# Semaphore ordering in a four-layer GNN kernel: GRU scratch column, Pool marker op in the scatter loop, layer-norm completion wait and the handoff between the two propagation passes

A Trainium2 kernel in raw Bass, reviewed for correctness before it was run.

## The reference

~~~python
import numpy as np
import jax
import jax.numpy as jnp
def _softmax(x, axis=-1):
    return jax.nn.softmax(x, axis=axis)
def _gelu(x):
    return jax.nn.gelu(x, approximate=True)
def _silu(x):
    return jax.nn.silu(x)
def _sigmoid(x):
    return jax.nn.sigmoid(x)
def _layernorm(x, axis=-1, eps=1e-05):
    m = jnp.mean(x, axis=axis, keepdims=True)
    v = jnp.var(x, axis=axis, keepdims=True)
    return (x - m) / jnp.sqrt(v + eps)
def _scatter_add(tgt, idx, src, axis=0):
    return tgt.at[idx].add(src)
def _segment_sum(src, seg, n):
    return jax.ops.segment_sum(src, seg, n)
kernel_name = 'mk_gnn_resnorm_d4_gnn_r32_523c3a'
def setup_inputs(seed: int=0):
    np.random.seed(seed)
    _w = jnp.asarray
    def _rec_inputs():
        import jax
        import jax.numpy as jnp
        _gk = jax.random.key(seed)
        x = -0.0008691 + 1 * jax.random.normal(jax.random.fold_in(_gk, 1), (3125, 128), jnp.float32)
        _s = jax.random.randint(jax.random.fold_in(_gk, 2), (25000,), 0, 3125, jnp.int32)
        _d = jax.random.randint(jax.random.fold_in(_gk, 3), (25000,), 0, 3125, jnp.int32)
        _loop = jnp.arange(3125, dtype=jnp.int32)
        src = jnp.concatenate([_s, _d, _loop])
        dst = jnp.concatenate([_d, _s, _loop])
        _o = jnp.argsort(dst, stable=True)
        src = src[_o]
        dst = dst[_o]
        edge_attr_128 = 5.93493e-05 + 1.00006 * jax.random.normal(jax.random.fold_in(_gk, 11), (53125, 128), jnp.float32)
        edge_type_2 = jax.random.randint(jax.random.fold_in(_gk, 13), (53125,), 0, 2, jnp.int32)
        edge_type_9 = jax.random.randint(jax.random.fold_in(_gk, 14), (53125,), 0, 9, jnp.int32)
        return (x, src, dst, edge_attr_128, edge_type_2, edge_type_9)
    x, src, dst, edge_attr_128, edge_type_2, edge_type_9 = _rec_inputs()
    def _L0_gnn_setup():
        import jax, jax.numpy as jnp
        import numpy as np
        N_NODES = 10000
        N_EDGES = 20000
        D = 128
        MEM = 128
        def _gru_step(x_t, w_ih, w_hh, b_ih, b_hh):
            H = x_t.shape[-1]
            gi = x_t @ w_ih.T + b_ih
            gh = jnp.broadcast_to(b_hh, gi.shape)
            i_r, i_z, i_n = (gi[:, :H], gi[:, H:2 * H], gi[:, 2 * H:])
            h_r, h_z, h_n = (gh[:, :H], gh[:, H:2 * H], gh[:, 2 * H:])
            r = jax.nn.sigmoid(i_r + h_r)
            z = jax.nn.sigmoid(i_z + h_z)
            n = jnp.tanh(i_n + r * h_n)
            return (1.0 - z) * n
        key = jax.random.key(seed)
        ks = jax.random.split(key, 10)
        s = 1.0 / np.sqrt(MEM)
        return {'x': jax.random.normal(ks[0], (N_NODES, D), dtype=jnp.float32), 'edge_index': jax.random.randint(ks[1], (2, N_EDGES), 0, N_NODES, dtype=jnp.int64), 'memory': jax.random.normal(ks[2], (1, MEM), dtype=jnp.float32), 'gru_w_ih': jax.random.uniform(ks[3], (3 * MEM, MEM), jnp.float32, -s, s), 'gru_w_hh': jax.random.uniform(ks[4], (3 * MEM, MEM), jnp.float32, -s, s), 'gru_b_ih': jax.random.uniform(ks[5], (3 * MEM,), jnp.float32, -s, s), 'gru_b_hh': jax.random.uniform(ks[6], (3 * MEM,), jnp.float32, -s, s), 'wt_w': jax.random.uniform(ks[7], (D * D, MEM), jnp.float32, -s, s), 'wt_b': jax.random.uniform(ks[8], (D * D,), jnp.float32, -s, s), 'lin_b': jax.random.uniform(ks[9], (D,), jnp.float32, -s, s)}
    _L0_gnn_all = _L0_gnn_setup()
    _L0_gnn_in = {k: v for k, v in _L0_gnn_all.items() if k in ('memory', 'gru_w_ih', 'gru_w_hh', 'gru_b_ih', 'gru_b_hh', 'wt_w', 'wt_b', 'lin_b')}
    del _L0_gnn_all
    def _L1_gnn_setup():
        import jax, jax.numpy as jnp
        import numpy as np
        IN_DIM = 128
        OUT_DIM = 128
        N_NODES = 10000
        N_EDGES = 20000
        key = jax.random.key(seed)
        ks = jax.random.split(key, 9)
        X = jax.random.normal(ks[0], (N_NODES, IN_DIM), dtype=jnp.float32)
        edge_index = jax.random.randint(ks[1], (2, N_EDGES), 0, N_NODES, dtype=jnp.int64)
        edge_types = jax.random.randint(ks[2], (N_EDGES,), 0, 2, dtype=jnp.int64)
        s = 1.0 / np.sqrt(IN_DIM)
        W_data = jax.random.uniform(ks[3], (OUT_DIM, IN_DIM), minval=-s, maxval=s, dtype=jnp.float32)
        b_data = jax.random.uniform(ks[4], (OUT_DIM,), minval=-s, maxval=s, dtype=jnp.float32)
        W_control = jax.random.uniform(ks[5], (OUT_DIM, IN_DIM), minval=-s, maxval=s, dtype=jnp.float32)
        b_control = jax.random.uniform(ks[6], (OUT_DIM,), minval=-s, maxval=s, dtype=jnp.float32)
        W_self = jax.random.uniform(ks[7], (OUT_DIM, IN_DIM), minval=-s, maxval=s, dtype=jnp.float32)
        b_self = jax.random.uniform(ks[8], (OUT_DIM,), minval=-s, maxval=s, dtype=jnp.float32)
        return {'X': X, 'edge_index': edge_index, 'edge_types': edge_types, 'W_data': W_data, 'b_data': b_data, 'W_control': W_control, 'b_control': b_control, 'W_self': W_self, 'b_self': b_self}
    _L1_gnn_all = _L1_gnn_setup()
    _L1_gnn_in = {k: v for k, v in _L1_gnn_all.items() if k in ('W_data', 'b_data', 'W_control', 'b_control', 'W_self', 'b_self')}
    del _L1_gnn_all
    def _L2_gnn_setup():
        import jax, jax.numpy as jnp
        import numpy as np
        N_NODES = 50000
        N_EDGES = 18750
        D = 128
        NUM_LAYERS = 2
        ALPHA = 0.5
        def _l2norm(v, axis):
            n = jnp.sqrt(jnp.sum(v * v, axis=axis, keepdims=True))
            return v / jnp.maximum(n, 1e-12)
        key = jax.random.key(seed)
        k1, k2, k3, k4 = jax.random.split(key, 4)
        x = jax.random.normal(k1, (N_NODES, D), dtype=jnp.float32)
        edge_index = jax.random.randint(k2, (2, N_EDGES), 0, N_NODES, dtype=jnp.int64)
        edge_attr = jax.random.normal(k3, (N_EDGES, D), dtype=jnp.float32)
        question_emb = jax.random.normal(k4, (1, D), dtype=jnp.float32)
        return {'x': x, 'edge_index': edge_index, 'edge_attr': edge_attr, 'question_emb': question_emb}
    _L2_gnn_all = _L2_gnn_setup()
    _L2_gnn_in = {k: v for k, v in _L2_gnn_all.items() if k in ('question_emb',)}
    del _L2_gnn_all
    def _L3_gnn_setup():
        import jax, jax.numpy as jnp
        import numpy as np
        NUM_EDGE_TYPES = 8
        HIDDEN = 128
        N_NODES = 50000
        N_EDGES = 18750
        def _gru_cell(x, h, W_ih, W_hh, b_ih, b_hh):
            H = h.shape[-1]
            gi = x @ W_ih.T + b_ih
            gh = h @ W_hh.T + b_hh
            i_r, i_z, i_n = (gi[:, :H], gi[:, H:2 * H], gi[:, 2 * H:])
            h_r, h_z, h_n = (gh[:, :H], gh[:, H:2 * H], gh[:, 2 * H:])
            r = jax.nn.sigmoid(i_r + h_r)
            z = jax.nn.sigmoid(i_z + h_z)
            n = jnp.tanh(i_n + r * h_n)
            return (1.0 - z) * n + z * h
        key = jax.random.key(seed)
        ks = jax.random.split(key, 10)
        H = HIDDEN
        h = jax.random.normal(ks[0], (N_NODES, H), dtype=jnp.float32)
        edge_index = jax.random.randint(ks[1], (2, N_EDGES), 0, N_NODES, dtype=jnp.int32)
        edge_type = jax.random.randint(ks[2], (N_EDGES,), 0, NUM_EDGE_TYPES + 1, dtype=jnp.int32)
        s = 1.0 / np.sqrt(H)
        W_msg = jax.random.uniform(ks[3], (H, H), jnp.float32, -s, s)
        b_msg = jax.random.uniform(ks[4], (H,), jnp.float32, -s, s)
        edge_embed = jax.random.normal(ks[5], (NUM_EDGE_TYPES + 1, H), dtype=jnp.float32)
        W_ih = jax.random.uniform(ks[6], (3 * H, H), jnp.float32, -s, s)
        W_hh = jax.random.uniform(ks[7], (3 * H, H), jnp.float32, -s, s)
        b_ih = jax.random.uniform(ks[8], (3 * H,), jnp.float32, -s, s)
        b_hh = jax.random.uniform(ks[9], (3 * H,), jnp.float32, -s, s)
        return {'h': h, 'edge_index': edge_index, 'edge_type': edge_type, 'num_nodes': N_NODES, 'W_msg': W_msg, 'b_msg': b_msg, 'edge_embed': edge_embed, 'W_ih': W_ih, 'W_hh': W_hh, 'b_ih': b_ih, 'b_hh': b_hh}
    _L3_gnn_all = _L3_gnn_setup()
    _L3_gnn_in = {k: v for k, v in _L3_gnn_all.items() if k in ('W_msg', 'b_msg', 'edge_embed', 'W_ih', 'W_hh', 'b_ih', 'b_hh')}
    del _L3_gnn_all
    return {'x': x, 'src': src, 'dst': dst, 'edge_attr_128': edge_attr_128, 'edge_type_2': edge_type_2, 'edge_type_9': edge_type_9, 'L0_gnn_memory': _L0_gnn_in['memory'], 'L0_gnn_gru_w_ih': _L0_gnn_in['gru_w_ih'], 'L0_gnn_gru_w_hh': _L0_gnn_in['gru_w_hh'], 'L0_gnn_gru_b_ih': _L0_gnn_in['gru_b_ih'], 'L0_gnn_gru_b_hh': _L0_gnn_in['gru_b_hh'], 'L0_gnn_wt_w': _L0_gnn_in['wt_w'], 'L0_gnn_wt_b': _L0_gnn_in['wt_b'], 'L0_gnn_lin_b': _L0_gnn_in['lin_b'], 'L1_gnn_W_data': _L1_gnn_in['W_data'], 'L1_gnn_b_data': _L1_gnn_in['b_data'], 'L1_gnn_W_control': _L1_gnn_in['W_control'], 'L1_gnn_b_control': _L1_gnn_in['b_control'], 'L1_gnn_W_self': _L1_gnn_in['W_self'], 'L1_gnn_b_self': _L1_gnn_in['b_self'], 'L2_gnn_question_emb': _L2_gnn_in['question_emb'], 'L3_gnn_W_msg': _L3_gnn_in['W_msg'], 'L3_gnn_b_msg': _L3_gnn_in['b_msg'], 'L3_gnn_edge_embed': _L3_gnn_in['edge_embed'], 'L3_gnn_W_ih': _L3_gnn_in['W_ih'], 'L3_gnn_W_hh': _L3_gnn_in['W_hh'], 'L3_gnn_b_ih': _L3_gnn_in['b_ih'], 'L3_gnn_b_hh': _L3_gnn_in['b_hh']}
def reference(x, src, dst, edge_attr_128, edge_type_2, edge_type_9, L0_gnn_memory, L0_gnn_gru_w_ih, L0_gnn_gru_w_hh, L0_gnn_gru_b_ih, L0_gnn_gru_b_hh, L0_gnn_wt_w, L0_gnn_wt_b, L0_gnn_lin_b, L1_gnn_W_data, L1_gnn_b_data, L1_gnn_W_control, L1_gnn_b_control, L1_gnn_W_self, L1_gnn_b_self, L2_gnn_question_emb, L3_gnn_W_msg, L3_gnn_b_msg, L3_gnn_edge_embed, L3_gnn_W_ih, L3_gnn_W_hh, L3_gnn_b_ih, L3_gnn_b_hh):
    import jax
    import jax.numpy as jnp
    def _L0_gnn_ref(x, edge_index, memory, gru_w_ih, gru_w_hh, gru_b_ih, gru_b_hh, wt_w, wt_b, lin_b):
        import jax, jax.numpy as jnp
        import numpy as np
        N_NODES = 10000
        N_EDGES = 20000
        D = 128
        MEM = 128
        def _gru_step(x_t, w_ih, w_hh, b_ih, b_hh):
            H = x_t.shape[-1]
            gi = x_t @ w_ih.T + b_ih
            gh = jnp.broadcast_to(b_hh, gi.shape)
            i_r, i_z, i_n = (gi[:, :H], gi[:, H:2 * H], gi[:, 2 * H:])
            h_r, h_z, h_n = (gh[:, :H], gh[:, H:2 * H], gh[:, 2 * H:])
            r = jax.nn.sigmoid(i_r + h_r)
            z = jax.nn.sigmoid(i_z + h_z)
            n = jnp.tanh(i_n + r * h_n)
            return (1.0 - z) * n
        update_memory = _gru_step(memory, gru_w_ih, gru_w_hh, gru_b_ih, gru_b_hh)[0]
        new_w = (update_memory @ wt_w.T + wt_b).reshape(lin_b.shape[0], x.shape[1])
        new_w = jax.lax.stop_gradient(new_w)
        src, dst = (edge_index[0], edge_index[1])
        agg = jax.ops.segment_sum(x[src], dst, num_segments=x.shape[0])
        h = x + agg
        return jax.nn.relu(h @ new_w.T + lin_b)
    def _L1_gnn_ref(X, edge_index, edge_types, W_data, b_data, W_control, b_control, W_self, b_self):
        import jax, jax.numpy as jnp
        import numpy as np
        IN_DIM = 128
        OUT_DIM = 128
        N_NODES = 10000
        N_EDGES = 20000
        src, dst = (edge_index[0], edge_index[1])
        Xs = X[src]
        m_data = Xs @ W_data.T + b_data
        m_ctrl = Xs @ W_control.T + b_control
        msg = jnp.where((edge_types == 0)[:, None], m_data, m_ctrl)
        agg = jax.ops.segment_sum(msg, dst, num_segments=X.shape[0])
        out = agg + (X @ W_self.T + b_self)
        return jax.nn.relu(out)
    def _L2_gnn_ref(x, edge_index, edge_attr, question_emb):
        import jax, jax.numpy as jnp
        import numpy as np
        N_NODES = 50000
        N_EDGES = 18750
        D = 128
        NUM_LAYERS = 2
        ALPHA = 0.5
        def _l2norm(v, axis):
            n = jnp.sqrt(jnp.sum(v * v, axis=axis, keepdims=True))
            return v / jnp.maximum(n, 1e-12)
        num_nodes = x.shape[0]
        src, dst = (edge_index[0], edge_index[1])
        q = _l2norm(question_emb[0], axis=0)
        edge_sim = _l2norm(edge_attr, axis=1) @ q
        deg = jax.ops.segment_sum(jnp.ones_like(edge_sim), dst, num_segments=num_nodes)
        deg = jnp.maximum(deg, 1.0)[:, None]
        for _ in range(NUM_LAYERS):
            msgs = x[src] * edge_sim[:, None]
            x_new = jax.ops.segment_sum(msgs, dst, num_segments=num_nodes)
            x_new = x_new / deg
            x = ALPHA * x + (1.0 - ALPHA) * x_new
        return x
    def _L3_gnn_ref(h, edge_index, edge_type, num_nodes, W_msg, b_msg, edge_embed, W_ih, W_hh, b_ih, b_hh):
        import jax, jax.numpy as jnp
        import numpy as np
        NUM_EDGE_TYPES = 8
        HIDDEN = 128
        N_NODES = 50000
        N_EDGES = 18750
        def _gru_cell(x, h, W_ih, W_hh, b_ih, b_hh):
            H = h.shape[-1]
            gi = x @ W_ih.T + b_ih
            gh = h @ W_hh.T + b_hh
            i_r, i_z, i_n = (gi[:, :H], gi[:, H:2 * H], gi[:, 2 * H:])
            h_r, h_z, h_n = (gh[:, :H], gh[:, H:2 * H], gh[:, 2 * H:])
            r = jax.nn.sigmoid(i_r + h_r)
            z = jax.nn.sigmoid(i_z + h_z)
            n = jnp.tanh(i_n + r * h_n)
            return (1.0 - z) * n + z * h
        src = edge_index[0]
        dst = edge_index[1]
        src_h = h[src] @ W_msg.T + b_msg
        emb = edge_embed[jnp.clip(edge_type, 0, NUM_EDGE_TYPES)]
        msg = src_h + emb
        messages = jax.ops.segment_sum(msg, dst, num_segments=num_nodes)
        h_new = _gru_cell(messages, h[:num_nodes], W_ih, W_hh, b_ih, b_hh)
        result = jnp.zeros_like(h).at[:num_nodes].set(h_new)
        return result
    edge_index = jnp.stack([src, dst])
    x = _layernorm(x + _L0_gnn_ref(x, edge_index, L0_gnn_memory, L0_gnn_gru_w_ih, L0_gnn_gru_w_hh, L0_gnn_gru_b_ih, L0_gnn_gru_b_hh, L0_gnn_wt_w, L0_gnn_wt_b, L0_gnn_lin_b), axis=-1)
    x = _layernorm(x + _L1_gnn_ref(x, edge_index, edge_type_2, L1_gnn_W_data, L1_gnn_b_data, L1_gnn_W_control, L1_gnn_b_control, L1_gnn_W_self, L1_gnn_b_self), axis=-1)
    x = _layernorm(x + _L2_gnn_ref(x, edge_index, edge_attr_128, L2_gnn_question_emb), axis=-1)
    x = _layernorm(x + _L3_gnn_ref(x, edge_index, edge_type_9, 3125, L3_gnn_W_msg, L3_gnn_b_msg, L3_gnn_edge_embed, L3_gnn_W_ih, L3_gnn_W_hh, L3_gnn_b_ih, L3_gnn_b_hh), axis=-1)
    return x
_drawn_inputs = setup_inputs
def setup_inputs(seed=0):
    import zlib
    import numpy as np
    out = dict(_drawn_inputs(seed))
    spreads = {}
    factors = {'edge_attr_128': 6.95,
     'L2_gnn_question_emb': 6.9,
     'L3_gnn_b_ih': 6.657,
     'L3_gnn_b_hh': 8.0}
    for name, (base, spread) in spreads.items():
        noise = np.random.default_rng([zlib.crc32(name.encode()), seed]).standard_normal(out[name].shape)
        drawn = base * np.exp(spread * noise) if base else spread * noise
        out[name] = jnp.asarray(drawn.astype(out[name].dtype))
    for name, factor in factors.items():
        out[name] = (out[name] * factor).astype(out[name].dtype)
    return out
~~~

## The kernel before

This version failed with a data race:

~~~text
RaceCondition: Single-core race (core 0)
WRITE(gru) without proper synchronization with prior op READ(gru) which is DVE instruction #20, but this WRITE is only synchronized with DVE instructions through #19.
Prior Instruction I-3502 : DVE TensorTensor wait:S[dve]>=14 out=[dt.float32@gru_set+3:[[8, 128], [1, 1]]] in=[dt.float32@gru_set+2:[[8, 128], [1, 1]], dt.float32@dn0_set+2:[[512, 128], [1, 1]]] op=AluOpType.add  update:S[gru_t]++1
Current Instruction I-3503 : DVE TensorScalarPtr out=[dt.float32@gru_set+2:[[8, 128], [1, 1]]] in=[dt.float32@gru_set+1:[[8, 128], [1, 1]], -1, 1] op0=AluOpType.mult reverse0=False op1=AluOpType.add reverse1=False apply_transpose=False is_tensor_scalar_addr=False is_scalar_tensor_tensor=False is_tensor_tensor_scan=False negate_second_output=False  update:S[dve]++1
~~~

~~~python
from contextlib import ExitStack
import concourse.bass as bass
from concourse import mybir
ALU = mybir.AluOpType
ACT = mybir.ActivationFunctionType
F32 = mybir.dt.float32
BF16 = mybir.dt.bfloat16
I32 = mybir.dt.int32
AXX = mybir.AxisListType.X
D = 128
N = 3125
E = 53125
B = 125
NB = N // B
G = 5
GB = NB // G
GW = GB * B
HALF = (313, 312)
T = E // B
CT = 25
NCH = T // CT
PIECE = GB * GW
ROW = 3136
NPIECE = G * G
ELEMS = NPIECE * 128 * ROW
F = 12
FN = F + 1
EPS = 1e-5
MAGIC = 12582912.0
FAR = 16777216.0
class Steps:
    def __init__(self, eng, sem):
        self.eng, self.sem, self.n = eng, sem, 0
    def __call__(self, ins):
        self.n += 1
        ins.then_inc(self.sem, 1)
        self.eng.wait_ge(self.sem, self.n)
def program(nc, x, src, dst, attr, ty2, ty9, mem, wih0, bih0, bhh0, wt, wtb, linb,
            wd, bd, wc, bc, ws, bs, quest, wmsg, bmsg, embed, wih, whh, bih, bhh, out):
    with ExitStack() as ctx:
        def sb(name, shape, dt=F32):
            return ctx.enter_context(nc.sbuf_tensor(name, shape, dt))
        def pb(name):
            return ctx.enter_context(nc.psum_tensor(name, [128, 512], F32))
        def sem(name):
            return ctx.enter_context(nc.semaphore(name))
        dense = [nc.dram_tensor(n, [ELEMS, 1], F32, kind="Internal").ap() for n in ("count_all", "count_ctrl", "sim_sum")]
        dense_v = [a.rearrange("(q p n) o -> q p (n o)", p=128, n=ROW) for a in dense]
        COUNT, CTRL, SIM = 0, 1, 2
        ring = sb("ring", [128, G, 3200])
        xa = sb("xa", [B, NB, D])
        xb = sb("xb", [B, NB, D])
        xc = sb("xc", [B, NB, D])
        xT = sb("xT", [D, N])
        cT = sb("cT", [D, N])
        wtr = sb("wtr", [128, 2, 1024])
        ei = xb[:, :, :].rearrange("p b d -> p (b d)").bitcast(I32)[:, 0:4 * T].rearrange("p (n t) -> p n t", t=T)
        ef = [cT[0:B, n * T:(n + 1) * T] for n in range(7)] + \
             [xc[:, :, :].rearrange("p b d -> p (b d)")[:, n * T:(n + 1) * T] for n in range(5)]
        feats = sb("feats", [B, T, F], BF16)
        vals = sb("vals", [B, T, 3])
        norm2 = sb("norm2", [B, T])
        dots = sb("dots", [B, T])
        iot_i = sb("iot_i", [128, 129], I32)
        iot = sb("iot", [128, 129])
        ident = sb("ident", [128, 128])
        tri = sb("tri", [128, 128])
        iota_bf = sb("iota_bf", [128, 128], BF16)
        zrow = sb("zrow", [128, 512], BF16)
        q_bc = sb("q_bc", [B, D])
        q_n = sb("q_n", [B, D])
        q_s = sb("q_s", [B, 4])
        kb = sb("kb", [B, B])
        kcol = sb("kcol", [B, 1])
        v3 = sb("v3", [B, 3])
        s3 = sb("s3", [B, 3])
        same = sb("same", [B, B])
        same_tri = sb("same_tri", [B, B])
        rank = sb("rank", [B, 1])
        idx = sb("idx", [B, 1], I32)
        ohoff = sb("ohoff", [B, B], BF16)
        ohdb = sb("ohdb", [B, NB])
        rhs12 = sb("rhs12", [B, NB, F], BF16)
        counts = sb("counts", [B, NB, FN])
        countsT = sb("countsT", [FN, N])
        halfdeg = sb("halfdeg", [B, NB])
        r0 = sb("r0", [FN, D])
        r1 = sb("r1", [FN, D])
        r3 = sb("r3", [FN, D])
        mem_c = sb("mem_c", [D, 1])
        wih0_s = sb("wih0_s", [D, 3 * D])
        b0 = sb("b0", [D, 2, 3])
        gru = sb("gru", [D, 8])
        wtb_s = sb("wtb_s", [D, D])
        nwT = sb("nwT", [D, D])
        w1 = sb("w1", [D, 3, D])
        wmsg_s = sb("wmsg_s", [D, D])
        wih_s = sb("wih_s", [D, 3 * D])
        whh_s = sb("whh_s", [D, 3 * D])
        b3 = sb("b3", [D, 2, 3])
        b3s = sb("b3s", [D, 3])
        agg = sb("agg", [D, GW])
        hT = sb("hT", [D, GW])
        mT = sb("mT", [D, GW])
        gr = sb("gr", [D, 4, GW])
        y = sb("y", [B, GB, D])
        yc = sb("yc", [B, GB, D])
        sq = sb("sq", [B, GB, D])
        st = sb("st", [B, 4, GB])
        epsc = sb("epsc", [128, 1])
        mark = sb("mark", [1, 1])
        acc = [pb("acc0"), pb("acc1")]
        dn = [pb("dn0"), pb("dn1")]
        tp = [pb("tp0"), pb("tp1")]
        cnt = pb("cnt")
        gx = pb("gx")
        names = """ld_edges ld_x ld_w ld_q zeroed iota_done consts edges_ready attr_in0 attr_in1 prod_done square_done
            sums_done vals_ready tile_ready keyrow same_ready tile_sums idx_ready tile_done scat0 scat1 scat2
            cnt_init counts_psum counts_sb countsT_ps countsT_sb q_ssq q_norm q_ready norm_in norm_out
            gi gru_ready0 gru_rz gru_t gru_n u_ready wt_in0 wt_in1 wt_used nw_psum nw_ready w_small
            acc_ready acc_free h_ready lin_ready lin_free xc_ready sq_ready sd_in sd_ready x_ready
            t_ready t_free xT_ready c0_ready tr_ready tr_free msg_ready m_ready gates_ready rz_ready gx_free n_in n_ready
            yT_ready yt_ready y_ready out_done zero_done dense_ready piece_used dve act pool agg_used""".split()
        S = {n: sem(n) for n in names}
        piece_in = [sem(f"piece_in{k}") for k in range(G)]
        attr_v = attr.rearrange("(p t) d -> p t d", p=B)
        attr_buf = [ring[0:B, 0, :].rearrange("p (t d) -> p t d", d=D), ring[0:B, 1, :].rearrange("p (t d) -> p t d", d=D)]
        prod = ring[0:B, 2, :].rearrange("p (t d) -> p t d", d=D)
        squa = ring[0:B, 3, :].rearrange("p (t d) -> p t d", d=D)
        zero = ring[:, 4, 0:ROW]
        PASSES = [(COUNT, xa), (COUNT, xb), (CTRL, xb), (SIM, xc), (SIM, xa), (COUNT, xb)]
        L0, L1A, L1B, L2A, L2B, L3 = range(6)
        block = ctx.enter_context(nc.Block())
        @block.sync
        def _(sp):
            for n, a in enumerate((dst, src, ty2, ty9)):
                sp.dma_start(ei[:, n, :], a.rearrange("(p t) -> p t", p=B)).then_inc(S["ld_edges"], 16)
            sp.dma_start(q_bc[:, :], quest.partition_broadcast(B).rearrange("p a d -> p (a d)")).then_inc(S["ld_q"], 16)
            sp.dma_start(xa[:, :, :], x.rearrange("(b p) d -> p b d", p=B)).then_inc(S["ld_x"], 16)
            for c in range(NCH):
                if c >= 2:
                    sp.wait_ge(S["prod_done"], c - 1)
                    sp.wait_ge(S["square_done"], c - 1)
                for lo, hi in ((0, 112), (112, B)):
                    sp.dma_start(attr_buf[c % 2][lo:hi], attr_v[lo:hi, c * CT:(c + 1) * CT, :]).then_inc(S[f"attr_in{c % 2}"], 16)
            sp.wait_ge(S["zeroed"], 1)
            for m in range(3):
                for q in range(NPIECE):
                    sp.dma_start(dense_v[m][q], zero).then_inc(S["zero_done"], 16)
            for m in range(3):
                sp.wait_ge(S[f"scat{m}"], 16 * T)
            for n, (m, _) in enumerate(PASSES):
                for g in range(G):
                    for k in range(G):
                        at = n * G + g
                        if at >= 1:
                            sp.wait_ge(S["piece_used"], (at - 1) * G + k + 1)
                        else:
                            sp.wait_ge(S["square_done"], NCH)
                            sp.wait_ge(S["prod_done"], NCH)
                            sp.wait_ge(S["sums_done"], NCH)
                        sp.dma_start(ring[:, k, 0:ROW], dense_v[m][g * G + k]).then_inc(piece_in[k], 16)
            out_v = out.rearrange("(b p) d -> p b d", p=B)
            for g in range(G):
                sp.wait_ge(S["x_ready"], 3 * G + g + 1)
                sp.dma_start(out_v[:, g * GB:(g + 1) * GB, :], xa[:, g * GB:(g + 1) * GB, :]).then_inc(S["out_done"], 16)
            sp.wait_ge(S["out_done"], 16 * G)
        @block.gpsimd
        def _(pool):
            nc.gpsimd.iota(iot_i[:, 0:128], pattern=[[1, 128]], base=0, channel_multiplier=0).then_inc(S["iota_done"], 1)
            nc.gpsimd.iota(iot_i[:, 128:129], pattern=[[1, 1]], base=0, channel_multiplier=1).then_inc(S["iota_done"], 1)
            nc.gpsimd.memset(zero, 0.0).then_inc(S["zeroed"], 1)
            pool.wait_ge(S["q_ready"], 1)
            for c in range(NCH):
                pool.wait_ge(S[f"attr_in{c % 2}"], 32 * (c // 2 + 1))
                if c >= 1:
                    pool.wait_ge(S["sums_done"], c)
                nc.gpsimd.tensor_tensor(prod, attr_buf[c % 2], q_n[:, :].unsqueeze(1).to_broadcast([B, CT, D]),
                                        ALU.mult).then_inc(S["prod_done"], 1)
            pool.wait_ge(S["zero_done"], 16 * 3 * NPIECE)
            nc.gpsimd.memset(mark[:, :], 0.0).then_inc(S["tile_done"], 1)
            last_elem = pool.to_reg(ELEMS - 1)
            with pool.Fori(0, T) as t:
                pool.wait_ge(S["idx_ready"], t + 1)
                nc.gpsimd.tensor_tensor(mark[:, :], mark[:, :], mark[:, :], ALU.add)
                for m in range(3):
                    nc.gpsimd.indirect_dma_start(
                        dense[m], bass.IndirectOffsetOnAxis(ap=idx[:, 0:1], axis=0), s3[:, m:m + 1], None,
                        bounds_check=last_elem, oob_is_err=True, compute_op=ALU.add).then_inc(S[f"scat{m}"], 16)
        @block.scalar
        def _(act):
            small = [(mem_c[:, :], mem), (wih0_s[:, :], wih0), (b0[:, 0, :], bih0), (b0[:, 1, :], bhh0), (wtb_s[:, :], wtb),
                     (w1[:, 0, :], wd), (w1[:, 1, :], wc), (w1[:, 2, :], ws), (wmsg_s[:, :], wmsg), (wih_s[:, :], wih),
                     (whh_s[:, :], whh), (b3[:, 0, :], bih), (b3[:, 1, :], bhh)]
            for o, i in small:
                act.dma_start(o, i).then_inc(S["ld_w"], 16)
            act.wait_ge(S["w_small"], 1)
            for o, i in ((r0[12:13, :], linb), (r1[0:1, :], bd), (r1[1:2, :], bc), (r1[12:13, :], bs), (r3[2:3, :], bmsg)):
                act.dma_start(o, i.rearrange("(a d) -> a d", a=1)).then_inc(S["ld_w"], 16)
            act.dma_start(r3[3:12, :], embed).then_inc(S["ld_w"], 16)
            act.wait_ge(S["q_ssq"], 1)
            nc.scalar.activation(q_s[:, 1:2], q_s[:, 0:1], ACT.Sqrt).then_inc(S["q_norm"], 1)
            act.wait_ge(S["gi"], 1)
            act.wait_ge(S["gru_ready0"], 1)
            for k in range(2):
                nc.scalar.activation(gru[:, k:k + 1], dn[0][:, k:k + 1], ACT.Sigmoid, bias=gru[:, 6 + k:7 + k]).then_inc(S["gru_rz"], 1)
            act.wait_ge(S["gru_t"], 1)
            nc.scalar.activation(gru[:, 4:5], gru[:, 3:4], ACT.Tanh).then_inc(S["gru_n"], 1)
            for c in range(16):
                if c >= 2:
                    act.wait_ge(S["wt_used"], c - 1)
                act.dma_start(wtr[:, c % 2, :], wt[:, c * 1024:(c + 1) * 1024]).then_inc(S[f"wt_in{c % 2}"], 16)
            for c in range(NCH):
                act.wait_ge(S[f"attr_in{c % 2}"], 32 * (c // 2 + 1))
                if c >= 1:
                    act.wait_ge(S["sums_done"], c)
                nc.scalar.activation(squa, attr_buf[c % 2], ACT.Square).then_inc(S["square_done"], 1)
            act.wait_ge(S["norm_in"], 1)
            nc.scalar.activation(norm2[:, :], norm2[:, :], ACT.Sqrt).then_inc(S["norm_out"], 1)
            for b in range(NB):
                act.wait_ge(S["countsT_ps"], b + 1)
                nc.scalar.copy(countsT[:, b * B:(b + 1) * B], tp[b % 2][0:FN, 0:B]).then_inc(S["countsT_sb"], 1)
            def transposed(turn):
                for c in range(7):
                    act.wait_ge(S["t_ready"], turn * 7 + c + 1)
                    lo, hi = c * 4, min(NB, c * 4 + 4)
                    nc.scalar.copy(xT[:, lo * B:hi * B], tp[c % 2][:, 0:(hi - lo) * B]).then_inc(S["t_free"], 1)
            def group_out(n, g, to):
                act.wait_ge(S["piece_used"], G * (n * G + g + 1))
                if n in (L0, L1B, L2A, L2B, L3) and n * G + g > 0 and not (n == L1B and g == 0):
                    act.wait_ge(S["agg_used"], used(n, g))
                for h in range(2):
                    nc.scalar.copy(to[:, h * HALF[0]:h * HALF[0] + HALF[h]], acc[h][:, 0:HALF[h]]).then_inc(S["acc_free"], 1)
            def used(n, g):
                return {L0: 0, L1B: G, L2A: 2 * G, L2B: 3 * G, L3: 4 * G}[n] + g
            def norm_part(k):
                act.wait_ge(S["xc_ready"], k + 1)
                nc.scalar.activation(sq[:, :, :], yc[:, :, :], ACT.Square).then_inc(S["sq_ready"], 1)
                act.wait_ge(S["sd_in"], k + 1)
                nc.scalar.activation(st[:, 2, :], st[:, 1, :], ACT.Sqrt, bias=epsc[0:B, 0:1], scale=1.0 / D).then_inc(S["sd_ready"], 1)
            transposed(0)
            for g in range(G):
                group_out(L0, g, agg)
                norm_part(g)
            transposed(1)
            for g in range(G):
                group_out(L1A, g, cT[:, g * GW:(g + 1) * GW])
            for g in range(G):
                group_out(L1B, g, agg)
                norm_part(G + g)
            for g in range(G):
                group_out(L2A, g, agg)
            for g in range(G):
                group_out(L2B, g, agg)
                norm_part(2 * G + g)
            transposed(2)
            for g in range(G):
                group_out(L3, g, agg)
                for h in range(2):
                    w, lo = HALF[h], h * HALF[0]
                    act.wait_ge(S["msg_ready"], 2 * g + h + 1)
                    nc.scalar.copy(mT[:, lo:lo + w], dn[h][:, 0:w]).then_inc(S["m_ready"], 1)
                    act.wait_ge(S["gates_ready"], 2 * g + h + 1)
                    for k in range(2):
                        nc.scalar.activation(gr[:, k, lo:lo + w], tp[k][:, 0:w], ACT.Sigmoid, bias=b3s[:, k:k + 1]).then_inc(S["rz_ready"], 1)
                    act.wait_ge(S["n_in"], 2 * g + h + 1)
                    nc.scalar.activation(gr[:, 2, lo:lo + w], gr[:, 3, lo:lo + w], ACT.Tanh, bias=b3[:, 0, 2:3]).then_inc(S["n_ready"], 1)
                act.wait_ge(S["yt_ready"], g + 1)
                nc.scalar.copy(y[:, 0:4, :], dn[0][0:B, :].rearrange("p (b d) -> p b d", d=D)).then_inc(S["y_ready"], 1)
                nc.scalar.copy(y[:, 4, :], dn[1][0:B, 0:D]).then_inc(S["y_ready"], 1)
                norm_part(3 * G + g)
        @block.tensor
        def _(pe):
            pe.wait_ge(S["ld_w"], 16 * 19)
            for k in range(3):
                last = nc.tensor.matmul(dn[0][:, k:k + 1], wih0_s[:, k * D:(k + 1) * D], mem_c[:, :], start=True, stop=True)
            last.then_inc(S["gi"], 1)
            pe.wait_ge(S["u_ready"], 1)
            for c in range(16):
                pe.wait_ge(S[f"wt_in{c % 2}"], 16 * (c // 2 + 1))
                for o in range(8):
                    last = nc.tensor.matmul(dn[1][:, c * 8 + o:c * 8 + o + 1], wtr[:, c % 2, o * D:(o + 1) * D], gru[:, 5:6],
                                            start=True, stop=True)
                last.then_inc(S["wt_used"], 1)
            pe.wait_ge(S["consts"], 1)
            nc.tensor.matmul(cnt[0:B, 0:NB * F], zrow[0:B, 0:B], zrow[0:B, 0:NB * F], start=True, stop=False,
                             skip_group_check=True).then_inc(S["cnt_init"], 1)
            pe.wait_ge(S["cnt_init"], 1)
            with pe.Fori(0, T) as t:
                pe.wait_ge(S["tile_ready"], t + 1)
                nc.tensor.transpose(tp[0][0:B, 0:B], kb[:, :], ident[0:B, 0:B]).then_inc(S["keyrow"], 1)
                nc.tensor.matmul(cnt[0:B, 0:NB * F], ohoff[:, :], rhs12[:, :, :].rearrange("p b f -> p (b f)"),
                                 start=False, stop=False, skip_group_check=True)
                pe.wait_ge(S["same_ready"], t + 1)
                nc.tensor.matmul(tp[1][0:B, 0:3], same[:, :], v3[:, :], start=True, stop=True).then_inc(S["tile_sums"], 1)
            nc.tensor.matmul(cnt[0:B, 0:NB * F], zrow[0:B, 0:B], zrow[0:B, 0:NB * F], start=False, stop=True,
                             skip_group_check=True).then_inc(S["counts_psum"], 1)
            pe.wait_ge(S["counts_sb"], 1)
            for b in range(NB):
                if b >= 2:
                    pe.wait_ge(S["countsT_sb"], b - 1)
                nc.tensor.transpose(tp[b % 2][0:FN, 0:B], counts[:, b, :], ident[0:B, 0:B]).then_inc(S["countsT_ps"], 1)
            pe.wait_ge(S["countsT_sb"], NB)
            def transposes(turn, xs):
                for c in range(7):
                    if turn * 7 + c >= 2:
                        pe.wait_ge(S["t_free"], turn * 7 + c - 1)
                    for b in range(c * 4, min(NB, c * 4 + 4)):
                        last = nc.tensor.transpose(tp[c % 2][:, (b % 4) * B:(b % 4 + 1) * B], xs[:, b, :], ident[0:B, 0:B])
                    last.then_inc(S["t_ready"], 1)
            def aggregate(n, g):
                xs = PASSES[n][1]
                if n * G + g >= 1:
                    pe.wait_ge(S["acc_free"], 2 * (n * G + g))
                for k in range(G):
                    pe.wait_ge(piece_in[k], 16 * (n * G + g + 1))
                    for r in range(GB):
                        s = k * GB + r
                        for h in range(2):
                            lo = r * GW + h * HALF[0]
                            last = nc.tensor.matmul(acc[h][:, 0:HALF[h]], xs[:, s, :], ring[0:B, k, lo:lo + HALF[h]],
                                                    start=(s == 0), stop=(s == NB - 1))
                    last.then_inc(S["piece_used"], 1)
            def linear(k, g, terms, bias):
                pe.wait_ge(S["h_ready"], k * G + g + 1)
                if k * G + g >= 1:
                    pe.wait_ge(S["lin_free"], k * G + g)
                for b in range(GB):
                    o = dn[b // 4][0:B, (b % 4) * D:(b % 4 + 1) * D]
                    for i, (lhs, base, w) in enumerate(terms):
                        nc.tensor.matmul(o, lhs[:, (base + b) * B:(base + b + 1) * B], w, start=(i == 0), stop=False)
                    last = nc.tensor.matmul(o, countsT[:, (g * GB + b) * B:(g * GB + b + 1) * B], bias, start=False, stop=True)
                last.then_inc(S["lin_ready"], 1)
            pe.wait_ge(S["ld_x"], 16)
            transposes(0, xa)
            pe.wait_ge(S["nw_ready"], 1)
            for g in range(G):
                aggregate(L0, g)
                linear(0, g, [(hT, 0, nwT[:, :])], r0[:, :])
            pe.wait_ge(S["x_ready"], G)
            transposes(1, xb)
            for g in range(G):
                aggregate(L1A, g)
            for g in range(G):
                aggregate(L1B, g)
                linear(1, g, [(hT, 0, w1[:, 0, :]), (agg, 0, w1[:, 1, :]), (xT, g * GB, w1[:, 2, :])], r1[:, :])
            pe.wait_ge(S["x_ready"], 2 * G)
            for n in (L2A, L2B):
                if n == L2B:
                    pe.wait_ge(S["tr_free"], G)
                for g in range(G):
                    aggregate(n, g)
                    pe.wait_ge(S["acc_free"], 2 * (n * G + g + 1))
                    if g or n == L2B:
                        pe.wait_ge(S["tr_free"], (n - L2A) * G + g)
                    for b in range(GB):
                        last = nc.tensor.transpose(dn[b // 4][0:B, (b % 4) * D:(b % 4 + 1) * D], agg[:, b * B:(b + 1) * B], ident[:, :])
                    last.then_inc(S["tr_ready"], 1)
            pe.wait_ge(S["x_ready"], 3 * G)
            transposes(2, xb)
            for g in range(G):
                aggregate(L3, g)
                pe.wait_ge(S["acc_free"], 2 * (L3 * G + g + 1))
                if g:
                    pe.wait_ge(S["y_ready"], 2 * g)
                for h in range(2):
                    w, lo = HALF[h], h * HALF[0]
                    nc.tensor.matmul(dn[h][:, 0:w], wmsg_s[:, :], agg[:, lo:lo + w], start=True, stop=False)
                    nc.tensor.matmul(dn[h][:, 0:w], r3[:, :], countsT[:, g * GW + lo:g * GW + lo + w],
                                     start=False, stop=True).then_inc(S["msg_ready"], 1)
                for h in range(2):
                    w, lo = HALF[h], h * HALF[0]
                    m, hh = mT[:, lo:lo + w], xT[:, g * GW + lo:g * GW + lo + w]
                    pe.wait_ge(S["m_ready"], 2 * g + h + 1)
                    if g or h:
                        pe.wait_ge(S["rz_ready"], 2 * (2 * g + h))
                        pe.wait_ge(S["n_in"], 2 * g + h)
                    else:
                        pe.wait_ge(S["t_free"], 21)
                    for k in range(2):
                        nc.tensor.matmul(tp[k][:, 0:w], wih_s[:, k * D:(k + 1) * D], m, start=True, stop=False)
                        nc.tensor.matmul(tp[k][:, 0:w], whh_s[:, k * D:(k + 1) * D], hh, start=False, stop=True)
                    nc.tensor.matmul(gx[:, 0:w], wih_s[:, 2 * D:3 * D], m, start=True, stop=True)
                    nc.tensor.matmul(cnt[:, 0:w], whh_s[:, 2 * D:3 * D], hh, start=True, stop=True).then_inc(S["gates_ready"], 1)
                pe.wait_ge(S["yT_ready"], 2 * (g + 1))
                for b in range(GB):
                    last = nc.tensor.transpose(dn[b // 4][0:B, (b % 4) * D:(b % 4 + 1) * D], hT[:, b * B:(b + 1) * B], ident[:, :])
                last.then_inc(S["yt_ready"], 1)
        @block.vector
        def _(dve):
            v = nc.vector
            step = Steps(dve, S["dve"])
            step(v.memset(r0[:, :], 0.0))
            step(v.memset(r1[:, :], 0.0))
            step(v.memset(epsc[:, :], EPS))
            v.memset(r3[:, :], 0.0).then_inc(S["w_small"], 1)
            step(v.memset(zrow[:, :], 0.0))
            dve.wait_ge(S["iota_done"], 2)
            step(v.tensor_copy(iot[:, :], iot_i[:, :]))
            step(v.tensor_copy(iota_bf[:, :], iot_i[:, 0:128]))
            step(v.tensor_scalar(ident[:, :], iot[:, 0:128], iot[:, 128:129], None, ALU.is_equal))
            step(v.memset(counts[:, :, :], 1.0))
            v.tensor_scalar(tri[:, :], iot[:, 0:128], iot[:, 128:129], None, ALU.is_lt).then_inc(S["consts"], 1)
            dve.wait_ge(S["ld_q"], 16)
            step(v.tensor_tensor(q_n[:, :], q_bc[:, :], q_bc[:, :], ALU.mult))
            step(v.tensor_reduce(q_s[:, 2:3], q_n[:, :], AXX, ALU.add))
            v.tensor_scalar(q_s[:, 0:1], q_s[:, 2:3], 1e-24, None, ALU.max).then_inc(S["q_ssq"], 1)
            dve.wait_ge(S["q_norm"], 1)
            step(v.reciprocal(q_s[:, 3:4], q_s[:, 1:2]))
            v.tensor_scalar(q_n[:, :], q_bc[:, :], q_s[:, 3:4], None, ALU.mult).then_inc(S["q_ready"], 1)
            dve.wait_ge(S["ld_w"], 16 * 19)
            step(v.tensor_tensor(b3s[:, :], b3[:, 0, :], b3[:, 1, :], ALU.add))
            v.tensor_tensor(gru[:, 6:8], b0[:, 0, 0:2], b0[:, 1, 0:2], ALU.add).then_inc(S["gru_ready0"], 1)
            dve.wait_ge(S["gru_rz"], 2)
            step(v.tensor_tensor(gru[:, 2:3], gru[:, 0:1], b0[:, 1, 2:3], ALU.mult))
            step(v.tensor_tensor(gru[:, 2:3], gru[:, 2:3], b0[:, 0, 2:3], ALU.add))
            v.tensor_tensor(gru[:, 3:4], gru[:, 2:3], dn[0][:, 2:3], ALU.add).then_inc(S["gru_t"], 1)
            step(v.tensor_scalar(gru[:, 2:3], gru[:, 1:2], -1.0, 1.0, ALU.mult, ALU.add))
            dve.wait_ge(S["gru_n"], 1)
            v.tensor_tensor(gru[:, 5:6], gru[:, 2:3], gru[:, 4:5], ALU.mult).then_inc(S["u_ready"], 1)
            dve.wait_ge(S["ld_edges"], 64)
            dstf, srcf, t2, t9, db, sbl, dg, sk, do, so, key, tmp = (ef[n] for n in range(12))
            for n in range(4):
                step(v.tensor_copy(ef[n], ei[:, n, :]))
            def floor_div(o, i, by):
                step(v.tensor_scalar(tmp, i, 1.0 / by, -0.5 + 0.5 / by, ALU.mult, ALU.add))
                step(v.tensor_scalar(o, tmp, MAGIC, -MAGIC, ALU.add, ALU.add))
            floor_div(db, dstf, B)
            floor_div(sbl, srcf, B)
            floor_div(dg, dstf, GW)
            floor_div(sk, sbl, GB)
            step(v.scalar_tensor_tensor(do, db, -float(B), dstf, ALU.mult, ALU.add))
            step(v.scalar_tensor_tensor(so, sbl, -float(B), srcf, ALU.mult, ALU.add))
            step(v.scalar_tensor_tensor(key, dg, float(G), sk, ALU.mult, ALU.add))
            step(v.scalar_tensor_tensor(key, key, 128.0, so, ALU.mult, ALU.add))
            step(v.scalar_tensor_tensor(key, key, float(ROW), dstf, ALU.mult, ALU.add))
            step(v.scalar_tensor_tensor(key, dg, -float(GW), key, ALU.mult, ALU.add))
            step(v.scalar_tensor_tensor(tmp, sk, -float(GB), sbl, ALU.mult, ALU.add))
            step(v.scalar_tensor_tensor(key, tmp, float(GW), key, ALU.mult, ALU.add))
            step(v.tensor_scalar(feats[:, :, 0], t2, 0.0, None, ALU.is_equal))
            step(v.tensor_scalar(feats[:, :, 1], t2, 0.0, None, ALU.not_equal))
            step(v.memset(feats[:, :, 2], 1.0))
            step(v.tensor_scalar(tmp, t9, 0.0, 8.0, ALU.max, ALU.min))
            step(v.tensor_tensor(feats[:, :, 3:12], tmp.unsqueeze(2).to_broadcast([B, T, 9]),
                                 iot[0:B, 0:9].unsqueeze(1).to_broadcast([B, T, 9]), ALU.is_equal))
            step(v.memset(vals[:, :, 0], 1.0))
            step(v.tensor_scalar(vals[:, :, 1], t2, 0.0, None, ALU.not_equal))
            for c in range(NCH):
                dve.wait_ge(S["square_done"], c + 1)
                step(v.tensor_reduce(norm2[:, c * CT:(c + 1) * CT], squa, AXX, ALU.add))
                dve.wait_ge(S["prod_done"], c + 1)
                v.tensor_reduce(dots[:, c * CT:(c + 1) * CT], prod, AXX, ALU.add).then_inc(S["sums_done"], 1)
            dve.wait_ge(S["sums_done"], NCH)
            v.tensor_scalar(norm2[:, :], norm2[:, :], 1e-24, None, ALU.max).then_inc(S["norm_in"], 1)
            dve.wait_ge(S["norm_out"], 1)
            step(v.reciprocal(norm2[:, :], norm2[:, :]))
            step(v.tensor_tensor(vals[:, :, 2], dots[:, :], norm2[:, :], ALU.mult))
            dve.wait_ge(S["wt_used"], 16)
            v.tensor_tensor(nwT[:, :], dn[1][:, 0:D], wtb_s[:, :], ALU.add).then_inc(S["nw_ready"], 1)
            base = step.n
            dve.wait_ge(S["tile_done"], 1)
            with dve.Fori(0, T) as t:
                def lk(k, ins):
                    ins.then_inc(S["dve"], 1)
                    dve.wait_ge(S["dve"], base + 4 * t + k)
                v.tensor_copy(kcol[:, :], key[:, bass.ds(t, 1)])
                v.tensor_copy(v3[:, :], vals[:, bass.ds(t, 1), :].rearrange("p a b -> p (a b)"))
                v.tensor_scalar(ohoff[:, :], iota_bf[0:B, 0:B], do[:, bass.ds(t, 1)], None, ALU.is_equal)
                lk(1, v.tensor_scalar(ohdb[:, :], iot[0:B, 0:NB], db[:, bass.ds(t, 1)], None, ALU.is_equal))
                v.tensor_tensor(rhs12[:, :, :], ohdb[:, :].unsqueeze(2).to_broadcast([B, NB, F]),
                                feats[:, bass.ds(t, 1), :].to_broadcast([B, NB, F]), ALU.mult)
                v.tensor_copy(kb[:, :], key[:, bass.ds(t, 1)].to_broadcast([B, B])).then_inc(S["tile_ready"], 1)
                dve.wait_ge(S["keyrow"], t + 1)
                lk(2, v.tensor_scalar(same[:, :], tp[0][0:B, 0:B], kcol[:, :], None, ALU.is_equal))
                v.tensor_tensor(same_tri[:, :], same[:, :], tri[0:B, 0:B], ALU.mult).then_inc(S["same_ready"], 1)
                dve.wait_ge(S["same_ready"], t + 1)
                lk(3, v.tensor_reduce(rank[:, :], same_tri[:, :], AXX, ALU.add))
                lk(4, v.scalar_tensor_tensor(idx[:, :], rank[:, :], FAR, kcol[:, :], ALU.mult, ALU.add))
                dve.wait_ge(S["tile_sums"], t + 1)
                v.tensor_copy(s3[:, :], tp[1][0:B, 0:3]).then_inc(S["idx_ready"], 1)
                for m in range(3):
                    dve.wait_ge(S[f"scat{m}"], 16 * (t + 1))
            step.n = base + 4 * T
            dve.wait_ge(S["counts_psum"], 1)
            v.tensor_copy(counts[:, :, 0:F], cnt[0:B, 0:NB * F].rearrange("p (b f) -> p b f", f=F)).then_inc(S["counts_sb"], 1)
            dve.wait_ge(S["counts_sb"], 1)
            step(v.tensor_scalar(halfdeg[:, :], counts[:, :, 2], 1.0, None, ALU.max))
            step(v.reciprocal(halfdeg[:, :], halfdeg[:, :]))
            step(v.tensor_scalar(halfdeg[:, :], halfdeg[:, :], 0.5, None, ALU.mult))
            def layernorm(k, g, xo):
                step(v.tensor_reduce(st[:, 0, :], y[:, :, :], AXX, ALU.add))
                step(v.tensor_scalar(st[:, 0, :], st[:, 0, :], 1.0 / D, None, ALU.mult))
                v.tensor_tensor(yc[:, :, :], y[:, :, :], st[:, 0, :].unsqueeze(2).to_broadcast([B, GB, D]), ALU.subtract)\
                    .then_inc(S["xc_ready"], 1)
                dve.wait_ge(S["sq_ready"], k * G + g + 1)
                v.tensor_reduce(st[:, 1, :], sq[:, :, :], AXX, ALU.add).then_inc(S["sd_in"], 1)
                dve.wait_ge(S["sd_ready"], k * G + g + 1)
                step(v.reciprocal(st[:, 3, :], st[:, 2, :]))
                v.tensor_tensor(xo[:, g * GB:(g + 1) * GB, :], yc[:, :, :], st[:, 3, :].unsqueeze(2).to_broadcast([B, GB, D]),
                                ALU.mult).then_inc(S["x_ready"], 1)
            def relu_add(k, g, xs):
                dve.wait_ge(S["lin_ready"], k * G + g + 1)
                v.scalar_tensor_tensor(y[:, 0:4, :], dn[0][0:B, :].rearrange("p (b d) -> p b d", d=D), 0.0,
                                       xs[:, g * GB:g * GB + 4, :], ALU.max, ALU.add)
                v.scalar_tensor_tensor(y[:, 4, :], dn[1][0:B, 0:D], 0.0, xs[:, g * GB + 4, :], ALU.max, ALU.add)\
                    .then_inc(S["lin_free"], 1)
                dve.wait_ge(S["lin_free"], k * G + g + 1)
            for g in range(G):
                dve.wait_ge(S["acc_free"], 2 * (L0 * G + g + 1))
                dve.wait_ge(S["t_free"], 7)
                v.tensor_tensor(hT[:, :], agg[:, :], xT[:, g * GW:(g + 1) * GW], ALU.add).then_inc(S["h_ready"], 1)
                dve.wait_ge(S["h_ready"], g + 1)
                dve.sem_inc(S["agg_used"], 1)
                relu_add(0, g, xa)
                layernorm(0, g, xb)
            for g in range(G):
                dve.wait_ge(S["acc_free"], 2 * (L1B * G + g + 1))
                dve.wait_ge(S["t_free"], 14)
                v.tensor_tensor(hT[:, :], cT[:, g * GW:(g + 1) * GW], agg[:, :], ALU.subtract).then_inc(S["h_ready"], 1)
                relu_add(1, g, xb)
                dve.sem_inc(S["agg_used"], 1)
                layernorm(1, g, xc)
            def mix(n, g, xs, to):
                dve.wait_ge(S["tr_ready"], (n - L2A) * G + g + 1)
                hd = halfdeg[:, g * GB:(g + 1) * GB].unsqueeze(2)
                v.tensor_tensor(yc[:, 0:4, :], dn[0][0:B, :].rearrange("p (b d) -> p b d", d=D),
                                hd[:, 0:4, :].to_broadcast([B, 4, D]), ALU.mult)
                v.tensor_tensor(yc[:, 4:5, :], dn[1][0:B, 0:D].unsqueeze(1), hd[:, 4:5, :].to_broadcast([B, 1, D]), ALU.mult)\
                    .then_inc(S["tr_free"], 1)
                dve.wait_ge(S["tr_free"], (n - L2A) * G + g + 1)
                dve.sem_inc(S["agg_used"], 1)
                step(v.scalar_tensor_tensor(to, xs[:, g * GB:(g + 1) * GB, :], 0.5, yc[:, :, :], ALU.mult, ALU.add))
            for g in range(G):
                mix(L2A, g, xc, xa[:, g * GB:(g + 1) * GB, :])
            for g in range(G):
                mix(L2B, g, xa, y[:, :, :])
                step(v.tensor_tensor(y[:, :, :], y[:, :, :], xc[:, g * GB:(g + 1) * GB, :], ALU.add))
                layernorm(2, g, xb)
            for g in range(G):
                for h in range(2):
                    w, lo = HALF[h], h * HALF[0]
                    r, z, n_, t_ = (gr[:, k, lo:lo + w] for k in range(4))
                    xx = xT[:, g * GW + lo:g * GW + lo + w]
                    yy = hT[:, lo:lo + w]
                    dve.wait_ge(S["gates_ready"], 2 * g + h + 1)
                    dve.wait_ge(S["rz_ready"], 2 * (2 * g + h + 1))
                    step(v.scalar_tensor_tensor(t_, cnt[:, 0:w], b3[:, 1, 2:3], r, ALU.add, ALU.mult))
                    v.tensor_tensor(t_, t_, gx[:, 0:w], ALU.add).then_inc(S["n_in"], 1)
                    dve.wait_ge(S["n_ready"], 2 * g + h + 1)
                    if g and not h:
                        dve.wait_ge(S["yt_ready"], g)
                    step(v.tensor_tensor(yy, xx, n_, ALU.subtract))
                    step(v.tensor_tensor(yy, yy, z, ALU.mult))
                    step(v.tensor_tensor(yy, yy, n_, ALU.add))
                    v.tensor_tensor(yy, yy, xx, ALU.add).then_inc(S["yT_ready"], 1)
                dve.wait_ge(S["msg_ready"], 2 * (g + 1))
                dve.sem_inc(S["agg_used"], 1)
                dve.wait_ge(S["y_ready"], 2 * (g + 1))
                layernorm(3, g, xa)
_INS = ['x', 'src', 'dst', 'edge_attr_128', 'edge_type_2', 'edge_type_9', 'L0_gnn_memory', 'L0_gnn_gru_w_ih',
        'L0_gnn_gru_b_ih', 'L0_gnn_gru_b_hh', 'L0_gnn_wt_w', 'L0_gnn_wt_b', 'L0_gnn_lin_b', 'L1_gnn_W_data',
        'L1_gnn_b_data', 'L1_gnn_W_control', 'L1_gnn_b_control', 'L1_gnn_W_self', 'L1_gnn_b_self',
        'L2_gnn_question_emb', 'L3_gnn_W_msg', 'L3_gnn_b_msg', 'L3_gnn_edge_embed', 'L3_gnn_W_ih', 'L3_gnn_W_hh',
        'L3_gnn_b_ih', 'L3_gnn_b_hh']
def kernel(**inputs):
    import numpy as _np
    import concourse.bacc as _bacc
    from concourse import mybir as _mybir
    from concourse.bass_utils import run_bass_kernel_spmd as _run
    def lay(name, a):
        if name == 'L0_gnn_wt_b':
            return a.reshape(D, D).T
        if 'gru_b' in name or name in ('L3_gnn_b_ih', 'L3_gnn_b_hh'):
            return a.reshape(3, D).T
        if '_W_' in name or '_w_ih' in name or name in ('L0_gnn_memory', 'L0_gnn_wt_w'):
            return a.T
        return a
    nc = _bacc.Bacc("TRN2", target_bir_lowering=False, num_devices=1)
    arrays, args = {}, []
    for name in _INS:
        a = _np.ascontiguousarray(lay(name, _np.asarray(inputs[name])))
        arrays[f"in_{name}"] = a
        args.append(nc.dram_tensor(f"in_{name}", a.shape, _mybir.dt.from_np(a.dtype), kind="ExternalInput").ap())
    args.append(nc.dram_tensor("out_0", (N, D), _mybir.dt.float32, kind="ExternalOutput").ap())
    program(nc, *args)
    r = _run(nc, [arrays], core_ids=[0])
    return r.results[0]["out_0"]
~~~

## The change

The kernel runs four graph layers with residual layer norm. It scatter-adds edge counts and similarities into dense DRAM blocks and aggregates node features with matmuls over those blocks. This revision gives `1 - z` its own GRU column, makes the Pool marker op signal `tile_done`, and has VectorE wait for that signal before the next tile. VectorE also waits on each layer-norm result, and the second propagation pass is gated on a new `x2_ready` semaphore raised once each mixed block is complete.

~~~diff
--- before.py
+++ after.py
@@ -89,9 +89,9 @@
         r3 = sb("r3", [FN, D])
         mem_c = sb("mem_c", [D, 1])
         wih0_s = sb("wih0_s", [D, 3 * D])
         b0 = sb("b0", [D, 2, 3])
-        gru = sb("gru", [D, 8])
+        gru = sb("gru", [D, 10])
         wtb_s = sb("wtb_s", [D, D])
         nwT = sb("nwT", [D, D])
         w1 = sb("w1", [D, 3, D])
         wmsg_s = sb("wmsg_s", [D, D])
@@ -119,9 +119,9 @@
             cnt_init counts_psum counts_sb countsT_ps countsT_sb q_ssq q_norm q_ready norm_in norm_out
             gi gru_ready0 gru_rz gru_t gru_n u_ready wt_in0 wt_in1 wt_used nw_psum nw_ready w_small
             acc_ready acc_free h_ready lin_ready lin_free xc_ready sq_ready sd_in sd_ready x_ready
             t_ready t_free xT_ready c0_ready tr_ready tr_free msg_ready m_ready gates_ready rz_ready gx_free n_in n_ready
-            yT_ready yt_ready y_ready out_done zero_done dense_ready piece_used dve act pool agg_used""".split()
+            yT_ready yt_ready y_ready out_done zero_done dense_ready piece_used dve act pool agg_used x2_ready""".split()
         S = {n: sem(n) for n in names}
         piece_in = [sem(f"piece_in{k}") for k in range(G)]
         attr_v = attr.rearrange("(p t) d -> p t d", p=B)
         attr_buf = [ring[0:B, 0, :].rearrange("p (t d) -> p t d", d=D), ring[0:B, 1, :].rearrange("p (t d) -> p t d", d=D)]
@@ -181,9 +181,9 @@
             nc.gpsimd.memset(mark[:, :], 0.0).then_inc(S["tile_done"], 1)
             last_elem = pool.to_reg(ELEMS - 1)
             with pool.Fori(0, T) as t:
                 pool.wait_ge(S["idx_ready"], t + 1)
-                nc.gpsimd.tensor_tensor(mark[:, :], mark[:, :], mark[:, :], ALU.add)
+                nc.gpsimd.tensor_tensor(mark[:, :], kcol[0:1, :], kcol[0:1, :], ALU.add).then_inc(S["tile_done"], 1)
                 for m in range(3):
                     nc.gpsimd.indirect_dma_start(
                         dense[m], bass.IndirectOffsetOnAxis(ap=idx[:, 0:1], axis=0), s3[:, m:m + 1], None,
                         bounds_check=last_elem, oob_is_err=True, compute_op=ALU.add).then_inc(S[f"scat{m}"], 16)
@@ -346,9 +346,9 @@
                 linear(1, g, [(hT, 0, w1[:, 0, :]), (agg, 0, w1[:, 1, :]), (xT, g * GB, w1[:, 2, :])], r1[:, :])
             pe.wait_ge(S["x_ready"], 2 * G)
             for n in (L2A, L2B):
                 if n == L2B:
-                    pe.wait_ge(S["tr_free"], G)
+                    pe.wait_ge(S["x2_ready"], G)
                 for g in range(G):
                     aggregate(n, g)
                     pe.wait_ge(S["acc_free"], 2 * (n * G + g + 1))
                     if g or n == L2B:
@@ -414,11 +414,11 @@
             dve.wait_ge(S["gru_rz"], 2)
             step(v.tensor_tensor(gru[:, 2:3], gru[:, 0:1], b0[:, 1, 2:3], ALU.mult))
             step(v.tensor_tensor(gru[:, 2:3], gru[:, 2:3], b0[:, 0, 2:3], ALU.add))
             v.tensor_tensor(gru[:, 3:4], gru[:, 2:3], dn[0][:, 2:3], ALU.add).then_inc(S["gru_t"], 1)
-            step(v.tensor_scalar(gru[:, 2:3], gru[:, 1:2], -1.0, 1.0, ALU.mult, ALU.add))
+            step(v.tensor_scalar(gru[:, 8:9], gru[:, 1:2], -1.0, 1.0, ALU.mult, ALU.add))
             dve.wait_ge(S["gru_n"], 1)
-            v.tensor_tensor(gru[:, 5:6], gru[:, 2:3], gru[:, 4:5], ALU.mult).then_inc(S["u_ready"], 1)
+            v.tensor_tensor(gru[:, 5:6], gru[:, 8:9], gru[:, 4:5], ALU.mult).then_inc(S["u_ready"], 1)
             dve.wait_ge(S["ld_edges"], 64)
             dstf, srcf, t2, t9, db, sbl, dg, sk, do, so, key, tmp = (ef[n] for n in range(12))
             for n in range(4):
                 step(v.tensor_copy(ef[n], ei[:, n, :]))
@@ -477,8 +477,9 @@
                 lk(3, v.tensor_reduce(rank[:, :], same_tri[:, :], AXX, ALU.add))
                 lk(4, v.scalar_tensor_tensor(idx[:, :], rank[:, :], FAR, kcol[:, :], ALU.mult, ALU.add))
                 dve.wait_ge(S["tile_sums"], t + 1)
                 v.tensor_copy(s3[:, :], tp[1][0:B, 0:3]).then_inc(S["idx_ready"], 1)
+                dve.wait_ge(S["tile_done"], t + 2)
                 for m in range(3):
                     dve.wait_ge(S[f"scat{m}"], 16 * (t + 1))
             step.n = base + 4 * T
             dve.wait_ge(S["counts_psum"], 1)
@@ -497,8 +498,9 @@
                 dve.wait_ge(S["sd_ready"], k * G + g + 1)
                 step(v.reciprocal(st[:, 3, :], st[:, 2, :]))
                 v.tensor_tensor(xo[:, g * GB:(g + 1) * GB, :], yc[:, :, :], st[:, 3, :].unsqueeze(2).to_broadcast([B, GB, D]),
                                 ALU.mult).then_inc(S["x_ready"], 1)
+                dve.wait_ge(S["x_ready"], k * G + g + 1)
             def relu_add(k, g, xs):
                 dve.wait_ge(S["lin_ready"], k * G + g + 1)
                 v.scalar_tensor_tensor(y[:, 0:4, :], dn[0][0:B, :].rearrange("p (b d) -> p b d", d=D), 0.0,
                                        xs[:, g * GB:g * GB + 4, :], ALU.max, ALU.add)
@@ -531,8 +533,9 @@
                 dve.sem_inc(S["agg_used"], 1)
                 step(v.scalar_tensor_tensor(to, xs[:, g * GB:(g + 1) * GB, :], 0.5, yc[:, :, :], ALU.mult, ALU.add))
             for g in range(G):
                 mix(L2A, g, xc, xa[:, g * GB:(g + 1) * GB, :])
+                dve.sem_inc(S["x2_ready"], 1)
             for g in range(G):
                 mix(L2B, g, xa, y[:, :, :])
                 step(v.tensor_tensor(y[:, :, :], y[:, :, :], xc[:, g * GB:(g + 1) * GB, :], ALU.add))
                 layernorm(2, g, xb)
~~~

## The check

The check is the build for the chip, then a run in the instruction-level simulator with its race detector on. The run must end, and the outputs must be finite and agree with the reference within bounds. The ways it can end:

A. it passes
B. a data race: two accesses to the same memory (SBUF, PSUM or DRAM) that nothing orders, a PSUM bank conflict among them
C. a semaphore race: a wait that different increments can meet, or an increment or clear that is not ordered with a wait and can change what the wait sees
D. deadlock or hang: instructions wait on each other for ever, whether the build finds the cycle, the simulator stops, or the run times out
E. NaN or inf turns up in an output or on the way
F. wrong values: finite, but they differ from the reference by more than the check allows
G. a read of memory that was never written or still holds another tile's data, or an access out of bounds
H. the build refuses the kernel: no space, an operand or instruction that the hardware rules do not allow, or a check of the builder such as low-precision accumulation
I. the chip stops the program with an error

## The review, before the run

The old report concerned a same-engine write after read, so VectorE, ScalarE and Pool must be checked against themselves as well as against each other.

**GRU column.** `gru[:, 8:9]` fits the new `[D, 10]` and has no earlier reader. `step` waits before the product reads it, and `gru[:, 4:5]` arrives through `gru_n`. Safe.

**Scatter loop, 425 trips.**
- `tile_done` is 1 after the memset and t+2 after trip t, which matches `dve.wait_ge(S["tile_done"], t + 2)`.
- Pool reads `kcol` after `idx_ready`, and VectorE rewrites it only after that wait.
- Successive writes of `mark` are ordered through `tile_done`, VectorE and `idx_ready`.
- `idx` and `s3` are rewritten only after all three `scat` waits, which also serialise the accumulates into each dense tensor.
- `kb`, `ohoff`, `rhs12`, `v3` and `same` are released by `tile_sums`, the last matmul of the trip.
- `tp[0]` is reused after `tile_ready`, and `tp[1]` after `same_ready`. Both signals follow the VectorE reads.
- `lk` adds four `dve` increments per trip, and `step.n = base + 4 * T` agrees.

**Indices.** The largest key is below 25·128·3136 = 10,035,200, under 2^24, so fp32 holds it exactly. One tile holds edges 425 apart in dst-sorted order. Mean degree is 17, so two edges of a tile share no destination. Rank is therefore 0, and `oob_is_err=True` never sees a FAR index.

**Ring and dense.** Pool waits for 16·75 on `zero_done` before scattering. SP waits for 16·425 on each `scat`, then for `square_done`, `prod_done` and `sums_done` before reusing the ring. Later pieces wait on `piece_used` per k, so each `piece_in[k]` has one DMA in flight. The `attr_in` phases are separated by both consumers.

**tp across turns.** At turn 1, c = 0, PE waits only for `t_free` 6, yet `tp[0]` was last copied by copy 7. PE has already waited for `x_ready` ≥ 5, and VectorE waited for `t_free` 7 before producing it. Turn 2 is covered likewise through 14. L3 waits for 21.

**dn and acc.** `lin_free`, `tr_free` and `y_ready` each cover both banks. `acc_free` counts 2 per group in the same order on PE and ScalarE. Eight PSUM tensors take eight banks. By the Trainium skill's PSUM page, a first matmul clears bits, not data, so the closed column groups in `dn[0]` survive later starts.

**agg.** `agg_used` must reach g, 10+g, 15+g and 20+g for L0, L2A, L2B and L3, and VectorE's five increments per layer supply that. The skipped wait at L1B, g = 0 is covered by ScalarE's earlier `xc_ready` wait.

**Layer norm and mix.** `yc` is read by the final multiply, and `mix` overwrites it directly. The new `x_ready` wait closes that. L2B aggregation reads all of `xa`. `x2_ready` rises after the `step` following each write, and PE waits for 5. The increments need only L2A work, so there is no cycle.

**L3.** `rz_ready` and `n_in` release `tp`, `cnt` and `gx`. `yt_ready` releases `hT`, and `m_ready` releases `dn`. No VectorE op takes two PSUM inputs.

**Aliases.** `ei` in `xb`, and `ef` in `cT` and `xc`, are dead before reuse. ScalarE's first `cT` write follows the count transposes, hence the loop.

**Numerics and space.** The MAGIC floor has a margin of 0.5/625, far above fp32 error there. `counts` column 12 stays 1.0 and carries the self biases. The formulas match the reference. SBUF totals about 209.6 KB per partition, under the roughly 208 KiB (213.0 KB) the skill's SBUF page calls usable.

**Least trusted place.** The dynamic scatter loop deserves the least trust: many orderings hold only transitively, and the earlier run stopped before reaching it.

A 70%, B 13%, C 2%, D 3%, E 1%, F 5%, G 3%, H 2%, I 1%

Forecast: A

## The result

The version passed the check.

## Why

**GRU column.** The earlier run decides this place. Its report names a TensorTensor that reads `gru_set+2` and a TensorScalarPtr that then writes `gru_set+2`, with VectorE "only synchronized with DVE instructions through #19" while the read is #20. Program order on one engine did not count as an order. The new version writes `gru[:, 8:9]`, which nothing reads earlier, and `step` waits before `v.tensor_tensor(gru[:, 5:6], gru[:, 8:9], gru[:, 4:5], ALU.mult)` uses it. The tile is now `[D, 10]`, so column 8 exists. Changing the write but leaving `gru[:, 2:3]` in the product would have given wrong weights.

**Marker op in the scatter loop.** It reads `kcol` and writes `mark` on Pool. VectorE rewrites `kcol` at the top of the next trip, so it must know that Pool has finished. The memset gives `tile_done` 1 and trip t gives t + 2, which is what `dve.wait_ge(S["tile_done"], t + 2)` asks. The next `idx_ready` then carries that order back to Pool, so two writes of `mark` are ordered as well. With `t + 1` the wait would be met one trip early, and only the `scat` waits, tied to the marker op by Pool's program order alone, would stand before the next write of `kcol`. The older form added `mark` to itself on each trip with no semaphore.

**`yc` between the last layer norm step and `mix`.** The final multiply reads `yc`. For L2B groups 1 to 4, VectorE goes straight on to `mix`, which waits only for `tr_ready` from PE and then writes `yc`. PE's transposes for that group do not depend on the multiply. `dve.wait_ge(S["x_ready"], k * G + g + 1)` closes this, and the count is exact at five per layer.

**`xa` between the two passes.** `tr_free` rises when `yc` is written, before the `step` that writes `xa`. Waiting for `tr_free` 5 left the last group's `xa` write uncovered, while `aggregate(L2B, g)` reads all 25 blocks. `x2_ready` is incremented after that `step` has waited, five times in L2A, and PE waits for `G`. None of the five needs L2B work, so no cycle arises. Incrementing before the `step` would have brought the gap back.

**`agg_used`.** It too is raised by a bare `dve.sem_inc`. Each one stands after a wait that covers the read of `agg`: `h_ready` in L0, `lin_free` in L1B, `tr_free` in `mix` and `msg_ready` in L3.

**Indices.** The key is one-to-one in source and destination and stays below 10,035,200, so fp32 is exact. A repeated pair in one tile would get an index past `last_elem`, with `oob_is_err=True`. The edges of a tile lie 425 apart in destination order, against a mean degree of 17, so repeats do not arise for these inputs.

**What is not settled.** Only the GRU race is shown by a run. Versions with the `x_ready` wait, the `x2_ready` gate or the `tile_done` signal left out: not run. That each would fail alone is an inference from the code. How many sets of inputs the pass covers and the margin to the error bound are not shown.

## On a chip

The Trainium skill's page "ScalarE: Activation LUTs" gives sqrt a loose generation budget, and every layer norm here uses it. Real timing of the 1275 accumulating scatters rests on the code alone, which waits for each trip's three completions. Nothing shown is a chip run.

## The review in hindsight

The review was right. What decided it was taking the old report as a class of fault, in "VectorE, ScalarE and Pool must be checked against themselves as well as against each other", and then closing several same-engine reuses, `mark` and `yc` among them, with a line each. For `yc` it named the final multiply, the overwrite in `mix` and the new `x_ready` wait. For `xa` it set the place of the `x2_ready` increment after the `step`.

It also worked the `tp[0]` reuse at turn 1 with numbers. The `t_free` wait alone is one short there, and the order comes through `x_ready` and VectorE's wait for 7.

One gap is real: it did not say that the `yc` reuse lies open only within L2B, from the second group on. Elsewhere, another wait stands between the multiply and the next write of `yc`.

## What to carry to other kernels

When a race report names two instructions of one engine, look for every other place where that engine overwrites what any earlier unwaited instruction of its own read, because program order did not count in the run above. When a semaphore stands for a finished buffer, check which write it follows: one raised for an intermediate result says nothing of the write after it. A bare semaphore increment needs a completed wait or an explicit drain before it that covers the access it announces.
